# A change to a kernel

A Trainium2 kernel in raw Bass. Each change is traced through the code before it is run; then its result is given, and at the end why.

## The inputs

From the reference program:

~~~python
kernel_name = 'mk_vit_tower_d1_tok_img1024_r4_f737c2'
~~~

The reference program's inputs, by name, type and shape:

~~~text
x: float32 [16, 3, 256, 256]
L0_tok_scharr: float32 [2, 1, 3, 3]
L0_attn_w_in: float32 [1336, 256]
L0_attn_w_out: float32 [256, 512]
L0_attn_dt_bias: float32 [8]
L0_attn_D: float32 [8]
L0_ffn_shared_w1: float32 [1024, 256]
L0_ffn_shared_w2: float32 [256, 1024]
L0_ffn_experts_w1: float32 [8, 1024, 256]
L0_ffn_experts_w2: float32 [8, 256, 1024]
L0_ffn_gate_w: float32 [8, 256]
~~~

## The kernel

This version passes the check below. Parts that the changes do not touch are left out, as marked.

~~~python
import concourse.bass as bass
from concourse import mybir
from contextlib import ExitStack
import numpy as np
F32, F16, I32 = mybir.dt.float32, mybir.dt.float16, mybir.dt.int32
ACT = mybir.ActivationFunctionType
ALU = mybir.AluOpType
AX = mybir.AxisListType
P = 128
NIMG, W = 16, 256
NT = NIMG * W // P
NTOK = NIMG * W
NH, HD, R, NS = 8, 64, 32, 128
DI = NH * HD
NE, HID = 8, 1024
UNIT = 2 * HID * W // P
# ... lines 17 to 23 stand in the diff
WI = C_M + NM
K_ID, K_UP, K_UNI, K_S, K_IO, K_TI, K_PH, K_TOK, K_END = 0, 128, 384, 512, 896, 904, 1032, 1160, 1192
GRAY = (0.2989, 0.587, 0.114)
MAGIC = 1.5 * 2.0 ** 23
S_U, S_W = 64.0, 256.0
S_OG = 16.0
# ... lines 30 to 32 left out
S_FX, S_FW, S_FH = 64.0, 1024.0, 256.0
# ... lines 34 to 37 left out
NHALF = 2 * NX
NEARLY = 1 + NE - NRES
# ... lines 40 to 44 left out
    def take(self, n, dt):
        cols = n * (1 if dt == F16 else 2)
        cols += cols % 2
        for a in self.areas:
            if a[1] + cols <= a[0].shape[1]:
                v = a[0][:, a[1]:a[1] + cols]
                a[1] += cols
                return v if dt == F16 else v.bitcast(dt)
        raise MemoryError(f"no room for {cols * 2} bytes: {[x[0].shape[1] - x[1] for x in self.areas]}")
def build(nc, x, consts, taps, edge_taps, w_in, w_out, bias_row, d_row, w_gate, w_ffn, slot_init, out):
    root = ExitStack()
    with root:
        ff = [root.enter_context(nc.sbuf_tensor(n, [P, (NE + 1) * UNIT], F16)) for n in ("ffn_hi", "ffn_lo")]
        scratch = root.enter_context(nc.sbuf_tensor("scratch", [P, 32000], F16))
        psum = [root.enter_context(nc.psum_tensor(f"bank{i}", [P, 512], F32)) for i in range(8)]
        h_dram = nc.dram_tensor("h_sum", (NTOK + T, W), F32).ap()
        xd = nc.dram_tensor("x_rows", (NTOK + T, W), F32).ap()
        sd = nc.dram_tensor("slot_table", (P * NHALF, 2), F32).ap()
        keep = Arena([scratch[:, 0:2600]])
        ident = keep.take(P, F32)
        logits = keep.take(NT * NE, F32)
# ... lines 66 to 72 stand in the diff
        rest = scratch[:, 2600:32000]
        mix = Arena([rest] + [f[:, NEARLY * UNIT:(NE + 1) * UNIT] for f in ff])
        m = dict(
            h_dram=h_dram, xd=xd, sd=sd, slot_init=slot_init, ident=ident, logits=logits, tok_no=tok_no, slots=slots,
            pairs=pairs, tile_expert=tile_expert, iota_e=iota_e, tri=tri, ones=ones, ff=ff, psum=psum, rest=rest)
# ... lines 78 to 81 left out
        setup_block(nc, m, x, consts, taps, edge_taps, w_in, w_out, bias_row, d_row, w_gate)
        mixer_block(nc, m, x, w_ffn)
        expert_block(nc, m, consts, w_ffn, out)
def mixer_memory(a, m):
    m["wi"] = [a.take(KC * WI, F16).rearrange("p (k n) -> p k n", k=KC) for _ in range(2)]
# ... lines 87 to 93 left out
    m["wg"] = a.take(KC * NE, F32).rearrange("p (k e) -> p k e", k=KC)
# ... lines 95 to 104 left out
    m["uT"] = [a.take(2 * W, F16).rearrange("p (k t) -> p k t", k=KC) for _ in range(2)]
# ... lines 106 to 125 left out
    m["xnT"] = a.take(2 * W, F32).rearrange("p (k t) -> p k t", k=KC)
    m["stage"] = a.take(NEARLY * UNIT // NIMG, F32)
# ... lines 128 to 135 left out
def setup_block(nc, m, x, consts, taps, edge_taps, w_in, w_out, bias_row, d_row, w_gate):
    with ExitStack() as ctx:
        sem = lambda n: ctx.enter_context(nc.semaphore(n))
# ... lines 139 to 154 left out
        n_wi = KC * WI
        parts = [(i * 1024, min(n_wi, (i + 1) * 1024)) for i in range(3)]
        assert parts[-1][1] == n_wi
        block = ctx.enter_context(nc.Block(name="setup"))
        @block.sync
        def _(sp):
            load_image(sp, m, x, 0)
            sp.dma_start(c_a[:, :], consts[:, 0:1024]).then_inc(s_const, 16)
            sp.dma_start(c_b[:, 0:K_END - 1024], consts[:, 1024:K_END]).then_inc(s_const, 16)
            sp.wait_ge(s_zero, 2)
            sp.dma_start(tapb, taps.rearrange("(o n) -> o n", o=1).to_broadcast([P, 18])).then_inc(s_const, 16)
            for q in range(3):
                sp.dma_start(etap[32 * q:32 * q + 3, :], edge_taps).then_inc(s_const, 16)
            sp.dma_start(m["bias_row"], bias_row.rearrange("(o n) -> o n", o=1).to_broadcast([P, NM])).then_inc(s_const, 16)
            sp.dma_start(m["d_row"], d_row.rearrange("(o n) -> o n", o=1).to_broadcast([P, NH])).then_inc(s_const, 16)
# ... lines 170 to 174 left out
        def _(act):
            for i, (a, b) in enumerate(parts):
# ... lines 177 to 179 left out
            nc.scalar.activation(m["greyf"], m["ximg"][:, 0], ACT.Copy, scale=GRAY[0]).then_inc(s_g0, 1)
            act.wait_ge(s_grey, 1)
            act.wait_ge(s_zero, 4)
            nc.scalar.activation(m["grey"][0][:, :, 1:W + 1], m["greyf"], ACT.Copy, scale=S_G).then_inc(s_yh, 1)
            act.wait_ge(s_wi, 64)
            for i, (a, b) in enumerate(parts):
                nc.scalar.activation(wi_flat[0][:, a:b], wstage[i][:, 0:b - a], ACT.Copy, scale=S_W).then_inc(s_hi, 1)
            nc.scalar.activation(wo_flat[0], wstage_o, ACT.Copy, scale=S_W).then_inc(s_hi, 1)
        @block.vector
        def _(dve):
# ... lines 190 to 195 left out
            STT = nc.vector.scalar_tensor_tensor
            dve.wait_ge(s_g0, 1)
            STT(m["greyf"], m["ximg"][:, 1], GRAY[1], m["greyf"], ALU.mult, ALU.add).then_inc(s_g1, 1)
            dve.wait_ge(s_g1, 1)
            STT(m["greyf"], m["ximg"][:, 2], GRAY[2], m["greyf"], ALU.mult, ALU.add).then_inc(s_grey, 1)
            dve.wait_ge(s_yh, 1)
            STT(m["grey"][1][:, :, 1:W + 1], m["greyf"], S_G, m["grey"][0][:, :, 1:W + 1], ALU.mult,
                ALU.subtract).then_inc(s_yl, 1)
# ... lines 204 to 208 left out
            nc.vector.tensor_copy(m["iota_e"], c_a[:, K_IO:K_IO + NE]).then_inc(s_zero, 1)
            nc.vector.tensor_copy(m["phase"], c_b[:, K_PH - 1024:K_PH - 1024 + P]).then_inc(s_zero, 1)
            nc.vector.tensor_copy(m["tok_no"], c_b[:, K_TOK - 1024:K_TOK - 1024 + NT]).then_inc(s_zero, 1)
            n = 0
            for ch in range(2):
                for dx in range(3):
                    for dy in range(3):
# ... lines 216 to 219 left out
                        else:
                            dve.wait_ge(s_band, n)
                            nc.vector.scalar_tensor_tensor(bandf[:, ch, dx, :], shift, tap, bandf[:, ch, dx, :],
                                                           ALU.mult, ALU.add).then_inc(s_band, 1)
# ... lines 224 to 227 left out
            nc.vector.scalar_tensor_tensor(m["band"][1].rearrange("p c d n -> p (c d n)"),
                                           bandf.rearrange("p c d n -> p (c d n)"), S_T,
                                           m["band"][0].rearrange("p c d n -> p (c d n)"),
                                           ALU.mult, ALU.subtract).then_inc(s_band, 1)
# ... lines 232 to 234 left out
            for mt, y in ((0, P - 1), (1, 0)):
                for q in range(3):
                    rows, cols = slice(32 * q, 32 * q + 3), slice(2 * mt, 2 * mt + 2)
                    o = m["edge_band"][rows, mt, :, y]
                    if q < 2:
                        nc.vector.tensor_copy(o, etap_hi[rows, cols]).then_inc(s_edge, 1)
                    else:
                        nc.vector.scalar_tensor_tensor(o, etap[rows, cols], S_T, etap_hi[rows, cols], ALU.mult,
                                                       ALU.subtract).then_inc(s_edge, 1)
        m["low_parts"] = [(wi_flat[1][:, a:b], wstage[i][:, 0:b - a], wi_flat[0][:, a:b]) for i, (a, b) in enumerate(parts)]
        m["low_parts"].append((wo_flat[1], wstage_o, wo_flat[0]))
def load_image(sp, m, x, b):
    sp.dma_start(m["ximg"].rearrange("p c m w -> p (c m) w"),
                 x[bass.ds(b * 768, 768), :].rearrange("(n p) w -> p n w", p=P)).then_inc(m["grey_sems"][0], 16)
def copy_halo(sp, m):
    for mt, row in ((0, 0), (1, P - 1)):
# ... lines 251 to 254 left out
def split3(pe, out, a, b, start, stop):
    pe.matmul(out, a[0], b[0], start=start, stop=False, skip_group_check=True)
    pe.matmul(out, a[0], b[1], start=False, stop=False, skip_group_check=True)
    return pe.matmul(out, a[1], b[0], start=False, stop=stop, skip_group_check=True)
def mixer_block(nc, m, x, w_ffn):
    with ExitStack() as ctx:
        sem = lambda n: ctx.enter_context(nc.semaphore(n))
# ... lines 262 to 297 left out
        def wait(eng, s, v):
            if not isinstance(v, int) or v > 0:
                eng.wait_ge(s, v)
# ... lines 301 to 306 left out
        def program(eng, pieces):
            def step(s, p):
                for name in ORDER:
                    if name not in pieces:
                        continue
                    ahead = {"A": 2, "B": 1, "C": 0, "D": -1}[STAGE.get(name, "B")]
                    if isinstance(s, int) and not 0 <= s + ahead < NIMG:
                        continue
                    if name in ("grey", "split") and isinstance(s, int) and s == -2:
                        continue
                    pieces[name](s + ahead, (p + ahead) % 2)
# ... lines 318 to 327 left out
        def _(sp):
            def slice_(b):
                sp.dma_start(m["stage"], w_ffn[:, bass.ds(b * n_stage, n_stage)]).then_inc(s_wst, 16)
# ... lines 331 to 342 left out
            def px(b, p):
# ... lines 344 to 346 left out
                for lo, hi in SHIFT:
                    sp.dma_start(xp[lo + 1:hi + 1, :, :], xs[lo:hi, :, :]).then_inc(s_prev, 16)
# ... lines 349 to 356 left out
            for d in (m["xd"], m["h_dram"]):
                for k in range(2):
                    sp.dma_start(d[NTOK + k * P:NTOK + (k + 1) * P, :], m["zero"]).then_inc(s_xfill, 16)
# ... lines 360 to 365 left out
        def _(act):
            A = nc.scalar.activation
            def grey(b, p):
                act.wait_ge(s_x, 16 * (b + 1))
                wait(act, s_yl, b)
                A(m["greyf"], m["ximg"][:, 0], ACT.Copy, scale=GRAY[0]).then_inc(s_g0, 1)
            def split(b, p):
                act.wait_ge(s_grey, b + 1)
                wait(act, s_conv, 2 * b)
                A(m["grey"][0][:, :, 1:W + 1], m["greyf"], ACT.Copy, scale=S_G).then_inc(s_yh, 1)
# ... lines 376 to 381 left out
            def h0(b, p):
                act.wait_ge(s_edge, 2 * b + 2)
                wait(act, s_h, b - 1)
                A(m["h0"][p], m["absb"][:, :, 0], ACT.Copy).then_inc(s_h0, 1)
            def uT(b, p):
                act.wait_ge(s_ut, b + 1)
                wait(act, s_pz, 2 * b)
                A(m["uT"][0], R3[:, :].rearrange("p (k t) -> p k t", k=KC), ACT.Copy, scale=S_U).then_inc(s_uh, 1)
            def w(b, p):
                act.wait_ge(s_wst, 16 * (b + 1))
                A(m["ff"][0][:, bass.ds(b * n_stage, n_stage)], m["stage"], ACT.Copy, scale=S_FW).then_inc(s_w1, 1)
            inv = 1.0 / (S_U * S_W)
            def pa(b, p):
# ... lines 395 to 397 left out
                A(m["brcr"], R0[:, :].rearrange("p (c t) -> p c t", c=2), ACT.Copy, scale=inv).then_inc(s_brcr, 1)
                act.wait_ge(s_mi, b + 1)
                A(m["ab"], m["mi"][:, :, 0:2 * NH], ACT.Abs).then_inc(s_ab, 1)
                act.wait_ge(s_ab, b + 1)
                A(m["ex"], m["ab"], ACT.Exp, scale=-1.0).then_inc(s_ex, 1)
                act.wait_ge(s_ex, b + 1)
                A(m["ln"], m["ex"], ACT.Ln, bias=1.0).then_inc(s_ln, 1)
                act.wait_ge(s_pn, b + 1)
                wait(act, s_gp, b)
                A(m["bncn"][0:96], R1[0:96, :].rearrange("p (c t) -> p c t", c=2), ACT.Copy, scale=inv).then_inc(s_bncn, 1)
            def pb(b, p):
                A(m["ttr"], m["mi"][:, :, 2 * NH:3 * NH], ACT.Tanh, scale=0.5).then_inc(s_tt, 1)
                A(m["tan"], m["mi"][:, :, 3 * NH:NM], ACT.Tanh).then_inc(s_ta, 1)
                act.wait_ge(s_pd, b + 1)
                A(m["dec1"], m["pd"], ACT.Exp, scale=-1.0).then_inc(s_al, 1)
            def pc(b, p):
                act.wait_ge(s_q, b + 1)
                A(m["qs"][0], m["qf"], ACT.Copy, scale=S_Q / 2).then_inc(s_qh, 1)
            def px(b, p):
                for mt, bk in ((0, R2), (1, R0)):
                    act.wait_ge(s_px, 2 * b + mt + 1)
                    wait(act, s_og, 2 * (b - 1))
                    A(m["xs"][p][:, mt], bk[:, :], ACT.Copy, scale=inv).then_inc(s_xs, 1)
            def z(mt):
                def piece(b, p):
                    act.wait_ge(s_pz, 2 * b + mt + 1)
                    wait(act, s_sz, 2 * b + mt)
                    A(m["tz"], R2[:, :], ACT.Tanh, scale=0.5 * inv).then_inc(s_tz, 1)
                return piece
            def sin(b, p):
                act.wait_ge(s_fr, b + 1)
                A(m["turn"], m["turn"], ACT.Sin, scale=TWO_PI / S_Q).then_inc(s_sin, 1)
            def cg(b, p):
                act.wait_ge(s_gp, b + 1)
                wait(act, s_full, NH * (b - 1))
                A(m["g0"][p], R3[:, 0:384], ACT.Copy).then_inc(s_g0s, 1)
# ... lines 434 to 451 left out
            def t3(b, p):
                act.wait_ge(s_nt, b + 1)
                wait(act, s_lg, b)
                A(m["xnT"], R1[:, :].rearrange("p (k t) -> p k t", k=KC), ACT.Copy).then_inc(s_ntc, 1)
# ... lines 456 to 459 left out
        def _(pool):
            g = nc.gpsimd
            def rstd(mv, rs, s_in, s_mid, s_out, b):
                pool.wait_ge(s_in, b + 1)
                alone(pool)
                g.tensor_scalar(rs, mv[:, :, 1:2], EPS, None, ALU.add).then_inc(s_mid, 1)
# ... lines 466 to 484 left out
            def bt(b, p):
                pool.wait_ge(s_sin, b + 1)
                wait(pool, s_sc, NH * (b - 1))
                g.tensor_tensor(m["ct"][p], m["turn"].rearrange("p (g t) -> p g t", g=4),
                                m["brcr"][:, 1:2, :].to_broadcast([P, 4, W]), ALU.mult).then_inc(s_ct, 1)
# ... lines 490 to 509 left out
        def _(dve):
            v = nc.vector
            STT, TS, TT = v.scalar_tensor_tensor, v.tensor_scalar, v.tensor_tensor
# ... lines 513 to 529 left out
            def grey(b, p):
                nw(s_g0, b)
                STT(m["greyf"], m["ximg"][:, 1], GRAY[1], m["greyf"], ALU.mult, ALU.add).then_inc(s_g1, 1)
                nw(s_g1, b)
                STT(m["greyf"], m["ximg"][:, 2], GRAY[2], m["greyf"], ALU.mult, ALU.add).then_inc(s_grey, 1)
            def split(b, p):
                nw(s_yh, b)
                STT(m["grey"][1][:, :, 1:W + 1], m["greyf"], S_G, m["grey"][0][:, :, 1:W + 1], ALU.mult,
                    ALU.subtract).then_inc(s_yl, 1)
            def ln1(b, p):
                for mt in range(2):
                    dve.wait_ge(s_abs, 2 * b + mt + 1)
                    TT(m["absb"][:, mt, 0], m["absb"][:, mt, 0], m["absb"][:, mt, 1], ALU.add).then_inc(s_edge, 1)
# ... lines 543 to 547 left out
            def uT(b, p):
                nw(s_uh, b)
                STT(m["uT"][1], R3[:, :].rearrange("p (k t) -> p k t", k=KC), S_U, m["uT"][0], ALU.mult,
                    ALU.subtract).then_inc(s_ul, 1)
            def w(b, p):
                nw(s_w1, b)
                at = bass.ds(b * n_stage, n_stage)
                STT(m["ff"][1][:, at], m["stage"], S_FW, m["ff"][0][:, at], ALU.mult, ALU.subtract).then_inc(s_w2, 1)
            def pa(b, p):
# ... lines 557 to 559 left out
                STT(m["mi"], R3[:, 384:384 + 2 * NM].rearrange("p (m n) -> p m n", m=2), inv,
                    m["bias_row"].rearrange("p (o n) -> p o n", o=1).to_broadcast([P, 2, NM]),
                    ALU.mult, ALU.add).then_inc(s_mi, 1)
                nw(s_mi, b)
                nw(s_ln, b)
                STT(m["sp"], m["mi"][:, :, 0:2 * NH], 0.0, m["ln"], ALU.max, ALU.add).then_inc(s_sp, 1)
                nw(s_sp, b)
                dt = m["sp"][:, :, 0:NH]
                STT(m["pd"], m["sp"][:, :, NH:2 * NH], 1e-4, dt, ALU.max, ALU.mult).then_inc(s_pd, 1)
            def pb(b, p):
# ... lines 570 to 581 left out
                STT(m["pc"][p][1], m["pd"], S_Q, m["pc"][p][0], ALU.mult, ALU.subtract).then_inc(s_pl, 1)
                nw(s_tt, b)
                TS(m["tr"], m["ttr"], 0.5, 0.5, ALU.mult, ALU.add).then_inc(s_tr, 1)
# ... lines 585 to 588 left out
                TT(m["omb"], dt, m["gam"], ALU.subtract).then_inc(s_omb, 1)
# ... lines 590 to 593 left out
            def pc(b, p):
                nw(s_qh, b)
                STT(m["qs"][1], m["qf"], S_Q / 2, m["qs"][0], ALU.mult, ALU.subtract).then_inc(s_ql, 1)
# ... lines 597 to 602 left out
            def z(mt):
                def piece(b, p):
                    dve.wait_ge(s_tz, 2 * b + mt + 1)
                    wait(dve, s_og, 2 * (b - 1))
                    STT(m["sz"][p][:, mt], m["tz"], 1.0, R2[:, :], ALU.add, ALU.mult).then_inc(s_sz, 1)
# ... lines 608 to 613 left out
            def th(b, p):
# ... lines 615 to 618 left out
                for i, bk in ((0, R0), (1, R1)):
                    TS(t3[:, i], bk[:, :], MAGIC * S_Q, -MAGIC * S_Q, ALU.add, ALU.add).then_inc(s_rnd, 1)
# ... lines 621 to 624 left out
            def bt(b, p):
                nw(s_sin, b)
                wait(dve, s_sc, NH * (b - 1))
                TT(m["bt"][p], m["turn"].rearrange("p (g t) -> p g t", g=4),
                   m["brcr"][:, 0:1, :].to_broadcast([P, 4, W]), ALU.mult).then_inc(s_bt, 1)
            def xi(b, p):
                dve.wait_ge(s_xb, 2 * b + 2)
                dve.wait_ge(s_xg, 2 * b + 2)
                TT(m["xin"][p], m["xin"][p], m["xprev"], ALU.add).then_inc(s_xin, 1)
            def pair(j):
                def k(b, p):
                    for i in range(2):
# ... lines 637 to 640 left out
                        TT(G[i][:, 0:384], G[i][:, 0:384], m["g0"][p], ALU.add).then_inc(s_full, 1)
# ... lines 642 to 648 left out
            def half(b, p, hh):
# ... lines 650 to 655 left out
                TT(m["og"][:, :, cols], y, m["xs"][p][:, :, cols], ALU.add).then_inc(s_yd, 1)
                dve.wait_ge(s_yd, 2 * b + hh + 1)
                TT(m["og"][:, :, cols], m["og"][:, :, cols], m["sz"][p][:, :, cols], ALU.mult).then_inc(s_og, 1)
            def t1(b, p):
                for mt in range(2):
                    dve.wait_ge(s_oh, 2 * b + mt + 1)
                    STT(m["ogT"][1][:, mt], (YB, CB)[mt][:, :].rearrange("p (c t) -> p c t", c=4), S_GATED,
                        m["ogT"][0][:, mt], ALU.mult, ALU.subtract).then_inc(s_ol, 1)
            def t2(b, p):
# ... lines 665 to 667 left out
                STT(m["hout"], R3[:, :].rearrange("p (m w) -> p m w", m=2), 1.0 / (S_OG * S_W), m["h0"][p],
                    ALU.mult, ALU.add).then_inc(s_h, 1)
# ... lines 670 to 676 left out
            def lg(b, p):
                dve.wait_ge(s_lg, b + 1)
                v.tensor_copy(m["logits"][:, bass.ds(b * 2 * NE, 2 * NE)], R1[:, 0:2 * NE]).then_inc(s_lgc, 1)
            for lo, w32, hi in m["low_parts"]:
                STT(lo, w32, S_W, hi, ALU.mult, ALU.subtract).then_inc(s_lo, 1)
# ... lines 682 to 685 left out
        def _(pe):
# ... lines 687 to 785 left out
            def pair(j):
                def k(b, p):
                    pc, cum = m["pc"][p], m["cum_t"]
                    if j == 0:
# ... lines 790 to 793 left out
                        pe.wait_ge(s_abs, min(2 * b + 4, 2 * NIMG) if isinstance(b, int) else 2 * b + 4)
                    else:
                        pe.wait_ge(s_dec, NH * b + 2 * j)
                    for i in range(2):
                        o = CB[:, i * W:(i + 1) * W]
                        hd = 2 * j + i
                        col = lambda q, mt: pc[q][:, mt, hd:hd + 1].to_broadcast([P, P])
# ... lines 801 to 832 left out
            def t2(b, p):
                ahead = min(b + 2, NIMG) if isinstance(b, int) else b + 2
                pe.wait_ge(s_g0s, ahead)
                pe.wait_ge(s_cumc, ahead)
                for mt in range(2):
                    pe.wait_ge(s_ol, 2 * b + mt + 1)
                    for c in range(4):
                        last = split3(nc.tensor, R3[:, mt * W:(mt + 1) * W], [t[:, mt, c, :] for t in m["ogT"]],
                                      [w[:, c, :] for w in wo], c == 0, c == 3)
                last.then_inc(s_op, 1)
            def t3(b, p):
                pe.wait_ge(s_xn, 2 * b + 2)
                pe.wait_ge(s_bncn, min(b + 3, NIMG) if isinstance(b, int) else b + 3)
                if isinstance(b, int) and b + 3 > NIMG:
                    pe.wait_ge(s_fr, NIMG)
                    wait(pe, s_lgc, b)
                for k in range(KC):
# ... lines 850 to 853 left out
            def lg(b, p):
                pe.wait_ge(s_ntc, b + 1)
                for mt in range(2):
                    for k in range(KC):
                        last = mm(R1[:, mt * NE:(mt + 1) * NE], m["xnT"][:, k, mt * P:(mt + 1) * P], m["wg"][:, k, :],
                                  start=k == 0, stop=k == KC - 1, skip_group_check=True)
                last.then_inc(s_lg, 1)
            program(pe, dict(conv=conv, turn=turn, pa=pa, px=px, cg=cg, th=th, z0=z(0), z1=z(1), t1=t1, t2=t2, t3=t3, lg=lg,
                             **{f"k{j}": pair(j) for j in range(4)}, **{f"y{j}": pair_y(j) for j in range(4)}))
def route_memory(a, m):
    e3 = lambda ap: ap.rearrange("p (t e) -> p t e", e=NE)
    rt = {n: e3(a.take(NT * NE, F32)) for n in ("eq", "cand", "l2", "hot1", "hot2", "tot", "incl", "pos")}
# ... lines 866 to 874 stand in the diff
    return ap.rearrange("p (t o) -> p t o", o=1).to_broadcast([P, NT, NE])
def _row(ap):
    return ap.rearrange("p (o e) -> p o e", o=1)
def chain(dve, rt, s_step, ins):
    rt["count"] += 1
    ins.then_inc(s_step, 1)
    dve.wait_ge(s_step, rt["count"])
def argmax(nc, dve, rt, m, s_step, src, best, where, hot):
    v = nc.vector
    chain(dve, rt, s_step, v.tensor_reduce(best, src, AX.X, ALU.max))
    chain(dve, rt, s_step, v.tensor_tensor(rt["eq"], src, _col(best), ALU.is_equal))
    chain(dve, rt, s_step, v.scalar_tensor_tensor(rt["cand"], rt["eq"], -float(NE), _row(m["iota_e"]).to_broadcast([P, NT, NE]),
                                                  ALU.mult, ALU.add))
    chain(dve, rt, s_step, v.tensor_reduce(where, rt["cand"], AX.X, ALU.min))
    chain(dve, rt, s_step, v.tensor_tensor(hot, rt["cand"], _col(where), ALU.is_equal))
def route_first(nc, dve, rt, m, s_step):
    argmax(nc, dve, rt, m, s_step, rt["L"], rt["m1"], rt["i1"], rt["hot1"])
    chain(dve, rt, s_step, nc.vector.scalar_tensor_tensor(rt["l2"], rt["hot1"], -1e30, rt["L"], ALU.mult, ALU.add))
def route_second(nc, dve, rt, m, s_step, s_diff, s_chosen):
    v = nc.vector
    argmax(nc, dve, rt, m, s_step, rt["l2"], rt["m2"], rt["i2"], rt["hot2"])
    v.tensor_tensor(rt["gap"], rt["m2"], rt["m1"], ALU.subtract).then_inc(s_diff, 1)
    v.tensor_tensor(rt["chosen"].rearrange("p (t e) -> p t e", e=NE), rt["hot1"], rt["hot2"], ALU.add).then_inc(s_chosen, 1)
    chain(dve, rt, s_step, v.memset(rt["ones32"], 1.0))
def route_gates(nc, dve, rt, m, s_step, s_exp):
# ... lines 900 to 902 left out
    chain(dve, rt, s_step, v.tensor_scalar(rt["den"], rt["egap"], 1.0, None, ALU.add))
    chain(dve, rt, s_step, v.reciprocal(rt["den"], rt["den"]))
# ... lines 905 to 907 left out
        last = v.tensor_copy(m["pairs"][:, :, k, 0], m["tok_no"])
    chain(dve, rt, s_step, last)
def route_ranks(nc, dve, rt, m, s_step, s_sums, PRE, TOT):
    v = nc.vector
    psum3 = lambda bank: bank[:, 0:NT * NE].rearrange("p (t e) -> p t e", e=NE)
    dve.wait_ge(s_sums, 1)
    chain(dve, rt, s_step, v.tensor_copy(rt["tot"], psum3(TOT)))
    for e in range(NE):
        last = v.tensor_tensor_scan(rt["incl"][:, :, e], rt["ones32"], rt["tot"][:, :, e], 0.0, ALU.mult, ALU.add)
    chain(dve, rt, s_step, last)
    chain(dve, rt, s_step, v.tensor_tensor(rt["pos"], rt["incl"], rt["tot"], ALU.subtract))
# ... lines 919 to 931 stand in the diff
        slot, half = rt[f"slot{i + 1}"], rt["half"]
        chain(dve, rt, s_step, v.tensor_tensor(rt["cand"], hot, rt["pos"], ALU.mult))
        chain(dve, rt, s_step, v.tensor_reduce(slot, rt["cand"], AX.X, ALU.add))
        chain(dve, rt, s_step, v.tensor_scalar(half, slot, 1.0 / P, -(P - 1) / (2.0 * P), ALU.mult, ALU.add))
        chain(dve, rt, s_step, v.tensor_scalar(half, half, MAGIC, -MAGIC, ALU.add, ALU.add))
        chain(dve, rt, s_step, v.tensor_scalar(half, half, 1.0 - P * NHALF, None, ALU.mult))
        chain(dve, rt, s_step, v.scalar_tensor_tensor(slot, slot, float(NHALF), half, ALU.mult, ALU.add))
        last = v.tensor_copy(m["slots"][i], slot)
        if i == 0:
            chain(dve, rt, s_step, last)
    last.then_inc(s_slots, 1)
# ... lines 943 to 959 stand in the diff
        s_xg = [sem(f"x_rows_gathered{r}") for r in range(2)]
        s_hb = [sem(f"h_tile_in_then_base_stored{r}") for r in range(2)]
        s_wst = [sem(f"late_weights_in{r}") for r in range(2)]
        s_tx, s_xh, s_xl = sem("xT_psum"), sem("xT_hi"), sem("xT_lo")
        s_l1, s_silu, s_hh, s_hl = sem("hidden_psum"), sem("hidden_silu"), sem("hidden_hi"), sem("hidden_lo")
# ... lines 965 to 967 left out
        s_add, s_copied, s_out = sem("y_added"), sem("rows_copied"), sem("out_stored")
        s_ti, s_step, s_diff, s_exp, s_chosen, s_sums, s_slots, s_table = (sem(n) for n in (
# ... lines 970 to 974 left out
        xT = [[a.take(KC * T, F16).rearrange("p (k t) -> p k t", k=KC) for _ in range(2)] for _ in range(2)]
        hs = [a.take(512, F32) for _ in range(2)]
        hT = [[a.take(HC * T, F16).rearrange("p (c t) -> p c t", c=HC) for _ in range(2)] for _ in range(2)]
# ... lines 978 to 981 left out
        ids = a.take(NHALF, I32)
        gate = a.take(NHALF, F32)
        rt = route_memory(Arena([f[:, NE * UNIT:(NE + 1) * UNIT] for f in m["ff"]]), m)
        H, TX, Y = m["psum"][0:4], m["psum"][4], m["psum"][5]
        PRE, TOT = m["psum"][6], m["psum"][7]
        ff = m["ff"]
        late0 = NEARLY * UNIT
        inv1, inv2 = 1.0 / (S_FX * S_FW), 1.0 / (S_FH * S_FW)
        def wait(eng, s, v):
            if not isinstance(v, int) or v > 0:
# ... lines 992 to 997 stand in the diff
            a, b = -(-lo // 2), hi // 2
            for i in range(lo, min(2 * a, hi)):
                step(i, i % 2)
            if b > a:
                with eng.Fori(a, b) as j:
                    for r in range(2):
                        step(2 * j + r, r)
            for i in range(max(2 * b, 2 * a), hi):
                step(i, i % 2)
        block = ctx.enter_context(nc.Block(name="experts"))
        @block.sync
        def _(sp):
            rows = lambda d, row: d[bass.ds(row, T), :].rearrange("(m p) w -> p m w", p=P)
            def load(i, r, row):
                wait(sp, s_tx, i - 1)
                sp.dma_start(xt[r], rows(m["xd"], row)).then_inc(s_x[r], 16)
            def h_tile(v):
                if 2 <= v < NFIRST + 2:
                    sp.wait_ge(s_hb[v % 2], 32 * (v // 2))
                sp.dma_start(pair(hb[v % 2]), rows(m["h_dram"], v * T)).then_inc(s_hb[v % 2], 16)
            def base_store(v):
                sp.wait_ge(s_y, v + 1)
                sp.dma_start(rows(m["h_dram"], v * T), pair(hb[v % 2])).then_inc(s_hb[v % 2], 16)
            def out_store(v):
                sp.wait_ge(s_y, v + NX + 1)
                sp.dma_start(rows(out, v * T), pair(hb[v % 2])).then_inc(s_out, 16)
            def slice_(k):
                if k >= 2:
                    sp.wait_ge(s_wl, k - 1)
                at = late0 + k * n_w
                sp.dma_start(stage[k % 2], w_ffn[:, at:at + n_w]).then_inc(s_wst[k % 2], 16)
            load(0, 0, 0)
            h_tile(0)
            load(1, 1, T)
# ... lines 1032 to 1038 stand in the diff
                    load(i + 1, (i + 1) % 2, (i + 1) * T)
                base_store(i - 2)
                h_tile(i)
                for k in (2 * (i - 1), 2 * (i - 1) + 1):
                    if k < NSPLIT:
                        slice_(k)
            base_store(S1 - 2)
# ... lines 1046 to 1057 stand in the diff
            out_store(NFIRST)
            sp.wait_ge(s_out, 16)
            h_tile(NFIRST + 2)
            out_store(NFIRST + 1)
            out_store(NFIRST + 2)
            sp.wait_ge(s_copied, 64)
            sp.wait_ge(s_out, 16 * (NSH - NFIRST))
        @block.gpsimd
        def _(pool):
            col = lambda ap, n: bass.IndirectOffsetOnAxis(ap=ap[:, n:n + 1], axis=0)
            def gather(i):
                wait(pool, s_tx, i - 1)
                for h in range(2):
                    pool.indirect_dma_start(xt[i % 2][:, h, :], None, m["xd"], col(ids, 2 * (i - S1) + h)).then_inc(s_xg[i % 2], 16)
            def add(i):
# ... lines 1073 to 1078 stand in the diff
            for t in range(NT):
                for k in range(2):
                    pool.indirect_dma_start(m["sd"], col(m["slots"][k], t), m["pairs"][:, t, k, :], None).then_inc(s_pairs, 16)
            pool.wait_ge(s_pairs, 32 * NT)
            pool.dma_start(tab.rearrange("p j c -> p (j c)"), m["sd"].rearrange("(p j) c -> p (j c)", p=P)).then_inc(s_tab, 16)
            pool.wait_ge(s_tab, 16)
# ... lines 1085 to 1087 left out
            for i in range(S1, S1 + 3):
# ... lines 1089 to 1091 left out
            for i in range(S1, S2):
                if i + 3 < S2:
                    gather(i + 3)
                add(i)
        @block.scalar
        def _(act):
            A = nc.scalar.activation
            def x_hi(i, r):
                wait(act, s_tx, i + 1)
                A(xT[r][0], TX[:, :].rearrange("p (k t) -> p k t", k=KC), ACT.Copy, scale=S_FX).then_inc(s_xh, 1)
            def silu(i, n):
# ... lines 1103 to 1117 stand in the diff
                step(i, r)
                for q in range(2):
                    k = 2 * i - 2 + q
                    wait(act, s_wst[q], 16 * i)
                    A(ff[0][:, bass.ds(k * n_w + late0, n_w)], stage[q], ACT.Copy, scale=S_FW).then_inc(s_wh, 1)
            x_hi(0, 0)
            step(0, 0)
            act.wait_ge(s_diff, 1)
            A(rt["egap"], rt["gap"], ACT.Exp).then_inc(s_exp, 1)
            for i in range(1, 4):
# ... lines 1128 to 1134 stand in the diff
            STT = v_.scalar_tensor_tensor
            def x_lo(i, r):
# ... lines 1137 to 1147 stand in the diff
                wait(dve, s_hb[slot], 16 * uses(v, slot) - (16 + unstored))
                wait(dve, s_l2, i + 1)
                STT(hb[slot], Y[:, :], inv2, hb[slot], ALU.mult, ALU.add).then_inc(s_y, 1)
            def y_sorted(i, r):
                wait(dve, s_l2, i + 1)
                wait(dve, s_add, 32 * i - 32 * (S1 + 1))
                for h in range(2):
                    last = v_.tensor_scalar(ysb[r][:, h, :], Y[:, h * W:(h + 1) * W], gate[:, bass.ds(2 * i - (2 * S1 - h), 1)],
                                            None, ALU.mult)
                last.then_inc(s_y, 1)
            def split(i):
                for q in range(2):
                    k = 2 * i - 2 + q
# ... lines 1161 to 1168 stand in the diff
                front(i, r)
                y_shared(i - 1, i - 1, 1 - r)
# ... lines 1171 to 1178 stand in the diff
            front(0, 0)
            route_second(nc, dve, rt, m, s_step, s_diff, s_chosen)
            front(1, 1)
            route_ranks(nc, dve, rt, m, s_step, s_sums, PRE, TOT)
            route_offsets(nc, dve, rt, m, s_step)
# ... lines 1184 to 1188 left out
            route_table(nc, dve, rt, m, s_step, s_ti, s_table)
            tiles(dve, splitting, 3, n_splitting)
            tiles(dve, shared, n_splitting, S1)
            front(S1, S1 % 2)
            y_shared(S1 - 1, S1 - 1, (S1 - 1) % 2)
# ... lines 1194 to 1210 stand in the diff
                else:
                    wait(pe, s_x[r], 8 * uses(i, r))
            def transposed(i, r):
                wait(pe, s_xl, i)
                for k in range(KC):
                    for mt in range(2):
                        last = nc.tensor.transpose(TX[:, k * T + mt * P:k * T + (mt + 1) * P],
# ... lines 1218 to 1222 left out
            def tx_gathered(i, r):
                wait(pe, s_xg[r], 16 * i + (32 - 16 * (S1 + (r - S1) % 2)))
                transposed(i, r)
            def l1(i, r, u):
                wait(pe, s_xl, i + 1)
                for n in range(4):
                    wait(pe, s_silu, 4 * i + (n - 3))
                    for c in range(2):
                        for k in range(KC):
                            w = [f[:, bass.ds(u + (k * HID + (2 * n + c) * P), P)] for f in ff]
# ... lines 1233 to 1244 stand in the diff
            def shared(i, r):
# ... lines 1246 to 1256 stand in the diff
            l1(1, 1, 0)
            tx(2, 0)
# ... lines 1259 to 1281 stand in the diff
    c[i, K_ID + i] = 1
    c[:, K_UP:K_UP + P] = i[:, None] <= i[None, :]
    c[:, K_UP + P:K_UP + W] = 1
    c[:, K_UNI:K_UNI + P] = i[:, None] < i[None, :]
    for dy in range(3):
        c[:, K_S + dy * P:K_S + (dy + 1) * P] = (i[:, None] == i[None, :] + dy - 1)
    c[:, K_IO:K_IO + NE] = np.arange(NE)
    c[:, K_TI:K_TI + P] = np.arange(P)
    c[:, K_TOK:K_TOK + NT] = i[:, None] + P * np.arange(NT)
    c[0, K_PH:K_PH + P] = np.where((i // R) % 2 == 0, 0.25 * S_Q, 0.0)
    return c
def _slot_init():
    c = np.zeros((P, NHALF, 2), np.float32)
    c[:, :, 0] = NTOK + np.arange(P)[:, None] + P * (np.arange(NHALF) % 2)[None, :]
    return c.reshape(P, NHALF * 2)
def kernel(x, L0_tok_scharr, L0_attn_w_in, L0_attn_w_out, L0_attn_dt_bias, L0_attn_D, L0_ffn_shared_w1,
# ... lines 1298 to 1302 left out
    wi = np.asarray(L0_attn_w_in).T
# ... lines 1304 to 1308 left out
    for a, b in zip(w1, w2):
        ffn += [chunks(np.asarray(a).T), chunks(np.asarray(b).T)]
    zeros = np.zeros(NM - NH, np.float32)
    arrays = {
        "x": asc(np.asarray(x).reshape(-1, W)),
        "consts": _constants(),
# ... lines 1315 to 1317 left out
        "w_out": asc(chunks(np.asarray(L0_attn_w_out).T)),
        "bias_row": asc(np.concatenate([np.asarray(L0_attn_dt_bias), zeros])),
        "d_row": asc(np.asarray(L0_attn_D)),
        "w_gate": asc(chunks(np.asarray(L0_ffn_gate_w).T).reshape(P, KC, NE)),
# ... lines 1322 to 1327 left out
    out = nc.dram_tensor("out", (NTOK, W), F32, kind="ExternalOutput").ap()
# ... lines 1329 to 1331 left out
~~~

## The check

Each version is built for the chip and then run in the instruction-level simulator with its race detector on. The run must end, and the outputs must be finite and agree with the reference within bounds. A version can fail by a data race, a semaphore race, a deadlock, NaN or inf, wrong values, a read of memory that it has not written, or a refusal by the build. The simulator fills memory that was never written with NaN and refuses most reads of bytes that still belong to an earlier tile.

## Change 1, to the kernel above

~~~diff
--- before.py
+++ after.py
@@ -17,7 +17,10 @@
 KC, HC = W // P, HID // P
 T = 2 * P
 NSH = NTOK // T
-NX = (2 * NTOK + NE * (T - 1)) // T
+NFULL = (2 * NTOK - NE * (T - 1) + T - 1) // T
+NPART = (2 * NTOK - NFULL * T + NE * (P - 1)) // P
+NX = NFULL + -(-NPART // 2)
+NU = NFULL + 2 * (NX - NFULL)
 C_BR, C_CR, C_BN, C_CN = 0, 128, 256, 352
 C_X, C_Z, C_M = 448, 960, 1472
 NM = 3 * NH + R
@@ -66,7 +69,7 @@
         tok_no = keep.take(NT, F32)
         slots = [keep.take(NT, I32) for _ in range(2)]
         pairs = keep.take(4 * NT, F32).rearrange("p (t k c) -> p t k c", k=2, c=2)
-        tile_expert = keep.take(NX, I32)
+        tile_expert = keep.take(NU, I32)
         iota_e = keep.take(NE, F32)
         tri = keep.take(P, F16)
         ones = keep.take(P, F16)
@@ -866,9 +869,9 @@
     rt["L"] = e3(m["logits"])
     rt["chosen"] = a.take(NT * NE, F16)
     rt.update({n: a.take(NT, F32) for n in ("m1", "m2", "i1", "i2", "gap", "egap", "den", "slot1", "slot2", "half", "ones32")})
-    rt.update({n: a.take(NE, F32) for n in ("n_tiles", "ends", "off")})
-    rt["tile_no"], rt["n_past"] = a.take(NX, F32), a.take(NX, F32)
-    rt["past"] = a.take(NX * NE, F32).rearrange("p (t e) -> p t e", e=NE)
+    rt.update({n: a.take(NE, F32) for n in ("n_full", "full_ends", "full_rows", "n_part", "part_ends", "jump")})
+    rt["tile_no"], rt["n_past"] = a.take(NU, F32), a.take(NU, F32)
+    rt["past"] = a.take(NU * NE, F32).rearrange("p (t e) -> p t e", e=NE)
     rt["count"] = 0
     return rt
 def _col(ap):
@@ -919,13 +922,32 @@
     chain(dve, rt, s_step, v.tensor_tensor(rt["pos"], psum3(PRE), rt["pos"], ALU.add))
 def route_offsets(nc, dve, rt, m, s_step):
     v = nc.vector
-    chain(dve, rt, s_step, v.tensor_scalar(rt["n_tiles"], rt["incl"][:, NT - 1, :], 1.0 / T, (T - 1) / (2.0 * T), ALU.mult,
-                                           ALU.add))
-    chain(dve, rt, s_step, v.tensor_scalar(rt["n_tiles"], rt["n_tiles"], MAGIC, -MAGIC, ALU.add, ALU.add))
-    chain(dve, rt, s_step, v.tensor_tensor_scan(rt["ends"], rt["ones32"][:, 0:NE], rt["n_tiles"], 0.0, ALU.mult, ALU.add))
-    chain(dve, rt, s_step, v.tensor_tensor(rt["off"], rt["ends"], rt["n_tiles"], ALU.subtract))
-    chain(dve, rt, s_step, v.scalar_tensor_tensor(rt["pos"], _row(rt["off"]).to_broadcast([P, NT, NE]), float(T), rt["pos"],
-                                                  ALU.mult, ALU.add))
+    step = lambda ins: chain(dve, rt, s_step, ins)
+    rounded = lambda t: step(v.tensor_scalar(t, t, MAGIC, -MAGIC, ALU.add, ALU.add))
+    over = lambda ap: _row(ap).to_broadcast([P, NT, NE])
+    full, ends, rows, part, part_ends, jump = (rt[n] for n in (
+        "n_full", "full_ends", "full_rows", "n_part", "part_ends", "jump"))
+    counts = rt["incl"][:, NT - 1, :]
+    step(v.tensor_scalar(full, counts, 1.0 / T, -(T - 1) / (2.0 * T), ALU.mult, ALU.add))
+    rounded(full)
+    step(v.tensor_tensor_scan(ends, rt["ones32"][:, 0:NE], full, 0.0, ALU.mult, ALU.add))
+    step(v.tensor_tensor(rows, ends, full, ALU.subtract))
+    step(v.tensor_scalar(rows, rows, float(NFULL), None, ALU.min))
+    step(v.tensor_scalar(ends, ends, float(NFULL), None, ALU.min))
+    step(v.tensor_tensor(full, ends, rows, ALU.subtract))
+    step(v.scalar_tensor_tensor(part, full, -float(T), counts, ALU.mult, ALU.add))
+    step(v.tensor_scalar(part, part, 1.0 / P, (P - 1) / (2.0 * P), ALU.mult, ALU.add))
+    rounded(part)
+    step(v.tensor_tensor_scan(part_ends, rt["ones32"][:, 0:NE], part, 0.0, ALU.mult, ALU.add))
+    step(v.tensor_tensor(jump, part_ends, part, ALU.subtract))
+    step(v.tensor_scalar(jump, jump, float(P), float(NFULL * T), ALU.mult, ALU.add))
+    step(v.scalar_tensor_tensor(jump, ends, -float(T), jump, ALU.mult, ALU.add))
+    step(v.tensor_scalar(full, full, float(T), None, ALU.mult))
+    step(v.tensor_scalar(rows, rows, float(T), None, ALU.mult))
+    step(v.tensor_tensor(rt["cand"], rt["pos"], over(full), ALU.is_ge))
+    step(v.tensor_tensor(rt["cand"], rt["cand"], over(jump), ALU.mult))
+    step(v.tensor_tensor(rt["pos"], rt["pos"], over(rows), ALU.add))
+    step(v.tensor_tensor(rt["pos"], rt["pos"], rt["cand"], ALU.add))
 def route_slots(nc, dve, rt, m, s_step, s_slots):
     v = nc.vector
     for i, hot in enumerate((rt["hot1"], rt["hot2"])):
@@ -943,17 +965,21 @@
 def route_table(nc, dve, rt, m, s_step, s_ti, s_table):
     v = nc.vector
     dve.wait_ge(s_ti, 16)
-    chain(dve, rt, s_step, v.tensor_tensor(rt["past"], rt["tile_no"].rearrange("p (t o) -> p t o", o=1).to_broadcast([P, NX, NE]),
-                                           _row(rt["ends"]).to_broadcast([P, NX, NE]), ALU.is_ge))
+    for lo, hi, ends in ((0, NFULL, rt["full_ends"]), (NFULL, NU, rt["part_ends"])):
+        n = hi - lo
+        last = v.tensor_tensor(rt["past"][:, lo:hi], rt["tile_no"][:, 0:n].rearrange("p (t o) -> p t o", o=1).to_broadcast([P, n, NE]),
+                               _row(ends).to_broadcast([P, n, NE]), ALU.is_ge)
+    chain(dve, rt, s_step, last)
     chain(dve, rt, s_step, v.tensor_reduce(rt["n_past"], rt["past"], AX.X, ALU.add))
     chain(dve, rt, s_step, v.tensor_scalar(rt["n_past"], rt["n_past"], NE - 1.0, None, ALU.min))
     chain(dve, rt, s_step, v.tensor_scalar(rt["n_past"], rt["n_past"], float(UNIT), float(UNIT), ALU.mult, ALU.add))
-    v.tensor_copy(m["tile_expert"][:, 0:NX], rt["n_past"]).then_inc(s_table, 1)
+    v.tensor_copy(m["tile_expert"][:, 0:NU], rt["n_past"]).then_inc(s_table, 1)
 def expert_block(nc, m, consts, w_ffn, out):
     with ExitStack() as ctx:
         sem = lambda n: ctx.enter_context(nc.semaphore(n))
         n_all = NSH + NX
         S1, S2 = NFIRST, NFIRST + NX
+        SP = S1 + NFULL
         n_w = NRES * UNIT // NSPLIT
         n_splitting = NSPLIT // 2 + 1
         s_x = [sem(f"x_tile_in{r}") for r in range(2)]
@@ -992,6 +1018,11 @@
                 eng.wait_ge(s, v)
         def alone(eng):
             eng.sem_inc(s_on, 1)
+        def hidden(t, n, paired):
+            if paired:
+                c, h = 4 * (n % 2), n // 2
+                return t[:, c:c + 4, h * P:(h + 1) * P]
+            return t[:, 2 * n:2 * n + 2, :]
         def uses(i, r):
             return i + (2 - r % 2)
         def tiles(eng, step, lo, hi):
@@ -1032,7 +1063,7 @@
             slice_(0)
             h_tile(1)
             slice_(1)
-            sp.dma_start(rt["tile_no"], consts[:, K_TI:K_TI + NX]).then_inc(s_ti, 16)
+            sp.dma_start(rt["tile_no"], consts[:, K_TI:K_TI + NU]).then_inc(s_ti, 16)
             load(2, 0, 2 * T)
             for i in range(2, S1):
                 if i + 1 < S1:
@@ -1046,12 +1077,12 @@
             base_store(S1 - 1)
             load(S2, S2 % 2, (S2 - NX) * T)
             load(S2 + 1, (S2 + 1) % 2, (S2 + 1 - NX) * T)
+            load(S2 + 2, S2 % 2, (S2 + 2 - NX) * T)
             sp.wait_ge(s_add, 32 * NX)
             h_tile(NFIRST)
             h_tile(NFIRST + 1)
             n = NFIRST * T // 16
             early = lambda d: d[0:NFIRST * T, :].rearrange("(q n) w -> q (n w)", q=16)
-            load(S2 + 2, S2 % 2, (S2 + 2 - NX) * T)
             for k in range(4):
                 c = slice(k * (n // 4) * W, (k + 1) * (n // 4) * W)
                 sp.dma_start(early(out)[:, c], early(m["h_dram"])[:, c]).then_inc(s_copied, 16)
@@ -1073,6 +1104,8 @@
                 pool.wait_ge(s_y, i + 1)
                 wait(pool, s_add, 32 * (i - S1))
                 for h in range(2):
+                    if h and i >= SP:
+                        pool.wait_ge(s_add, 32 * (i - S1) + 16)
                     pool.indirect_dma_start(m["h_dram"], col(ids, 2 * (i - S1) + h), ysb[i % 2][:, h, :], None,
                                             compute_op=ALU.add).then_inc(s_add, 16)
             pool.wait_ge(s_slots, 1)
@@ -1103,15 +1136,15 @@
                 wait(act, s_l1, 4 * i + (n + 1))
                 wait(act, s_hl, 4 * i + (n - 1))
                 A(hs[n % 2], H[n][:, :], ACT.Silu, scale=inv1).then_inc(s_silu, 1)
-            def h_hi(i, r, n):
+            def h_hi(i, r, n, paired):
                 wait(act, s_silu, 4 * i + (n + 1))
                 wait(act, s_l2, i - 1)
-                A(hT[r][0][:, 2 * n:2 * n + 2, :], hs[n % 2].rearrange("p (c t) -> p c t", c=2), ACT.Copy,
+                A(hidden(hT[r][0], n, paired), hs[n % 2].rearrange("p (c t) -> p c t", c=4 if paired else 2), ACT.Copy,
                   scale=S_FH).then_inc(s_hh, 1)
-            def step(i, r):
+            def step(i, r, paired=False):
                 for n in range(4):
                     silu(i, n)
-                    h_hi(i, r, n)
+                    h_hi(i, r, n, paired)
                 if not isinstance(i, int) or i + 1 < n_all:
                     x_hi(i + 1, 1 - r)
             def splitting(i, r):
@@ -1128,7 +1161,9 @@
                 splitting(i, i % 2)
             act.wait_ge(s_table, 1)
             tiles(act, splitting, 4, n_splitting)
-            tiles(act, step, n_splitting, n_all)
+            tiles(act, step, n_splitting, SP)
+            tiles(act, lambda i, r: step(i, r, True), SP, S2)
+            tiles(act, step, S2, n_all)
         @block.vector
         def _(dve):
             v_ = nc.vector
@@ -1137,11 +1172,11 @@
                 wait(dve, s_xh, i + 1)
                 STT(xT[r][1], TX[:, :].rearrange("p (k t) -> p k t", k=KC), S_FX, xT[r][0], ALU.mult,
                     ALU.subtract).then_inc(s_xl, 1)
-            def h_lo(i, r):
+            def h_lo(i, r, paired):
                 for n in range(4):
                     wait(dve, s_hh, 4 * i + (n + 1))
-                    c = slice(2 * n, 2 * n + 2)
-                    STT(hT[r][1][:, c, :], hs[n % 2].rearrange("p (c t) -> p c t", c=2), S_FH, hT[r][0][:, c, :],
+                    hi, lo = (hidden(t, n, paired) for t in hT[r])
+                    STT(lo, hs[n % 2].rearrange("p (c t) -> p c t", c=4 if paired else 2), S_FH, hi,
                         ALU.mult, ALU.subtract).then_inc(s_hl, 1)
             def y_shared(i, v, slot):
                 unstored = 16 if isinstance(v, int) and v - 2 >= NFIRST else 0
@@ -1161,8 +1196,8 @@
                     wait(dve, s_wh, k + 1)
                     at = bass.ds(k * n_w + late0, n_w)
                     STT(ff[1][:, at], stage[q], S_FW, ff[0][:, at], ALU.mult, ALU.subtract).then_inc(s_wl, 1)
-            def front(i, r):
-                h_lo(i, r)
+            def front(i, r, paired=False):
+                h_lo(i, r, paired)
                 if not isinstance(i, int) or i + 1 < n_all:
                     x_lo(i + 1, 1 - r)
             def shared(i, r):
@@ -1171,8 +1206,8 @@
             def splitting(i, r):
                 shared(i, r)
                 split(i)
-            def sorted_(i, r):
-                front(i, r)
+            def sorted_(i, r, paired=False):
+                front(i, r, paired)
                 y_sorted(i - 1, 1 - r)
             x_lo(0, 0)
             route_first(nc, dve, rt, m, s_step)
@@ -1194,17 +1229,21 @@
             dve.wait_ge(s_ids, 2)
             for i in range(S1 + 1, S1 + 4):
                 sorted_(i, i % 2)
-            tiles(dve, sorted_, S1 + 4, S2 + 1)
+            tiles(dve, sorted_, S1 + 4, SP)
+            tiles(dve, lambda i, r: sorted_(i, r, True), SP, S2)
+            sorted_(S2, S2 % 2)
             for i in range(S2 + 1, n_all):
                 front(i, i % 2)
                 y_shared(i - 1, i - 1 - NX, (i - 1 - NX) % 2)
             y_shared(n_all - 1, NSH - 1, (NSH - 1) % 2)
         @block.tensor
         def _(pe):
-            def unit_of(i):
-                if isinstance(i, int) and not S1 <= i < S2:
-                    return 0
-                return pe.value_load(m["tile_expert"][0:1, bass.ds(i - S1, 1)], min_val=0, max_val=NE * UNIT)
+            def expert(n):
+                return pe.value_load(m["tile_expert"][0:1, bass.ds(n, 1)], min_val=0, max_val=NE * UNIT)
+            def full_unit(i):
+                return expert(i - S1)
+            def part_units(i):
+                return [expert(2 * i - (2 * SP - NFULL - h)) for h in range(2)]
             def x_ready(i, r):
                 if isinstance(i, int) and i >= S2:
                     wait(pe, s_x[r], 16 * len([k for k in (*range(S1), *range(S2, i + 1)) if k % 2 == r]))
@@ -1233,12 +1272,23 @@
                             last = split3(nc.tensor, H[n][:, c * T:(c + 1) * T], w, [t[:, k, :] for t in xT[r]], k == 0,
                                           k == KC - 1)
                     last.then_inc(s_l1, 1)
-            def l2(i, r, u):
+            def l1_parts(i, r, units):
+                wait(pe, s_xl, i + 1)
+                for n in range(4):
+                    wait(pe, s_silu, 4 * i + (n - 3))
+                    u, h = units[n // 2], n // 2
+                    for c in range(4):
+                        for k in range(KC):
+                            w = [f[:, bass.ds(u + (k * HID + (4 * (n % 2) + c) * P), P)] for f in ff]
+                            last = split3(nc.tensor, H[n][:, c * P:(c + 1) * P], w,
+                                          [t[:, k, h * P:(h + 1) * P] for t in xT[r]], k == 0, k == KC - 1)
+                    last.then_inc(s_l1, 1)
+            def l2(i, r, units):
                 wait(pe, s_hl, 4 * i + 4)
                 wait(pe, s_y, i)
                 for mt in range(2):
                     for c in range(HC):
-                        w = [f[:, bass.ds(u + (KC * HID + c * W), W)] for f in ff]
+                        w = [f[:, bass.ds(units[mt] + (KC * HID + c * W), W)] for f in ff]
                         last = split3(nc.tensor, Y[:, mt * W:(mt + 1) * W], [t[:, c, mt * P:(mt + 1) * P] for t in hT[r]],
                                       w, c == 0, c == HC - 1)
                 last.then_inc(s_l2, 1)
@@ -1246,11 +1296,15 @@
                 l1(i, r, 0)
                 if not isinstance(i, int) or i + 1 < n_all:
                     tx(i + 1, 1 - r)
-                l2(i - 1, 1 - r, 0)
+                l2(i - 1, 1 - r, [0, 0])
             def sorted_(i, r):
-                l1(i, r, unit_of(i))
+                l1(i, r, full_unit(i))
                 tx_gathered(i + 1, 1 - r)
-                l2(i - 1, 1 - r, unit_of(i - 1))
+                l2(i - 1, 1 - r, [full_unit(i - 1)] * 2)
+            def parts(i, r):
+                l1_parts(i, r, part_units(i))
+                tx_gathered(i + 1, 1 - r)
+                l2(i - 1, 1 - r, part_units(i - 1))
             tx(0, 0)
             l1(0, 0, 0)
             tx(1, 1)
@@ -1259,23 +1313,29 @@
             pe.wait_ge(s_chosen, 1)
             nc.tensor.matmul(PRE[:, 0:NT * NE], m["tri"], rt["chosen"], start=True, stop=True)
             nc.tensor.matmul(TOT[:, 0:NT * NE], m["ones"], rt["chosen"], start=True, stop=True).then_inc(s_sums, 1)
-            l2(0, 0, 0)
+            l2(0, 0, [0, 0])
             tiles(pe, shared, 2, S1 - 1)
             l1(S1 - 1, (S1 - 1) % 2, 0)
-            l2(S1 - 2, S1 % 2, 0)
+            l2(S1 - 2, S1 % 2, [0, 0])
             tx_gathered(S1, S1 % 2)
             pe.wait_ge(s_table, 1)
             pe.wait_ge(s_wl, NSPLIT)
-            sorted_(S1, S1 % 2)
-            tiles(pe, sorted_, S1 + 1, S2 - 1)
-            l1(S2 - 1, (S2 - 1) % 2, unit_of(S2 - 1))
+            l1(S1, S1 % 2, full_unit(S1))
+            tx_gathered(S1 + 1, (S1 + 1) % 2)
+            l2(S1 - 1, (S1 - 1) % 2, [0, 0])
+            tiles(pe, sorted_, S1 + 1, SP)
+            l1_parts(SP, SP % 2, part_units(SP))
+            tx_gathered(SP + 1, (SP + 1) % 2)
+            l2(SP - 1, (SP - 1) % 2, [full_unit(SP - 1)] * 2)
+            tiles(pe, parts, SP + 1, S2 - 1)
+            l1_parts(S2 - 1, (S2 - 1) % 2, part_units(S2 - 1))
             tx(S2, S2 % 2)
-            l2(S2 - 2, S2 % 2, unit_of(S2 - 2))
+            l2(S2 - 2, S2 % 2, part_units(S2 - 2))
             l1(S2, S2 % 2, 0)
             tx(S2 + 1, (S2 + 1) % 2)
-            l2(S2 - 1, (S2 - 1) % 2, unit_of(S2 - 1))
+            l2(S2 - 1, (S2 - 1) % 2, part_units(S2 - 1))
             tiles(pe, shared, S2 + 1, n_all)
-            l2(n_all - 1, (n_all - 1) % 2, 0)
+            l2(n_all - 1, (n_all - 1) % 2, [0, 0])
 def _constants():
     c = np.zeros((P, K_END), np.float32)
     i = np.arange(P)
~~~

### Trace

1. Hunks in order.
- Constants: `NX` becomes `NFULL` plus half of `NPART`, and `NU` is new.
- `tile_expert`, `tile_no`, `n_past` and `past` are sized by `NU`. Six small arrays replace `n_tiles`, `ends` and `off`.
- `route_offsets` is rewritten, and `route_table` uses two ranges.
- `SP` and `hidden` are new.
- Sync: the `tile_no` load has `NU` columns, and `load(S2 + 2...)` moves up.
- Pool: `add` gains a wait on `s_add`.
- Scalar and vector: `h_hi`, `h_lo`, `step`, `front` and `sorted_` get `paired`, and the `tiles` ranges are split.
- Tensor: `full_unit`, `part_units`, `l1_parts`, `parts` and `l2` with two units are new, and the call sequence changes.

2. Numbers. `NTOK` = 4096, `T` = 256, `NE` = 8. `NFULL` = (8192 − 2040 + 255)//256 = 6407//256 = 25. `NPART` = (8192 − 6400 + 1016)//128 = 2808//128 = 21. `NX` = 25 + 11 = 36 and `NU` = 47. The old `NX` was 10232//256 = 39. `NSH` = 16, so `n_all` goes from 55 to 52. The sync tail stores three late tiles and waits for `16 * (NSH - NFIRST)`, so `NFIRST` = 13: `S1` = 13, `SP` = 38, `S2` = 49 (formerly 52). The parities of `NX`, `S2` and `n_all` all flip.

3. Do 25 full tiles always exist? The sum of floor(c/256) is at least 6152/256, so at least 25. Clipping the prefix at 25 then leaves 1792 rows, at most 21 parts in 22 places. The greatest slot is below 6400 + 21·128 = 9088, under 128·72 = 9216.

4. Roundings. For `full`, c = 256k + 255 gives k + 0.498, which rounds to k; remainder 0 gives k − 0.498, also k. For `part`, remainder 1 gives 0.504 → 1 and remainder 0 gives 0.496 → 0. A rank past the full rows becomes pos + 256·rows + 6400 + 128·(parts before) − 256·ends. Since ends = rows + full, that is 6400 + 128·(parts before) + pos − 256·full, as intended. `jump` is formed before `full` is scaled, and every step is chained on `s_step`.

5. Table. Places 0..24 compare with `full_ends`, 25..46 with `part_ends` from `tile_no` 0..21. Place 46 can exceed every end; it counts 8 and is clipped to 7. The two comparisons write disjoint ranges, with the chain on the later one. `part_units` indexes 2(i − 38) + 25 + h: i = 38 gives 25, 26 and i = 48 gives 45, 46.

6. Space. Route: eight 512-column arrays fill one 4096-column area. The rest needs 256 + 704 + 96 + 188 + 752 = 1996 columns of the second. `tile_expert` grows by 16 columns; the listed `keep` takes stay near 1600 of 2600.

7. Layout of a paired tile. `l1_parts` puts chunk 4(n%2) + c of half n//2 into `H[n][:, c*P:(c+1)*P]`. `hidden` for n = 0, 1, 2, 3 gives chunks 0–3 and 4–7 of half 0, then the same of half 1. That agrees with the `c=4` view of `hs` and with `l2` reading `mt*P`. Could a new `start` in one bank spoil an earlier group? The Trainium skill's PSUM page says `first_mm` clears bits and not data; each group ends before the next opens, so finished sums stay.

8. Accumulation. Two halves of a paired tile may name one token. The DMA page says an accumulate's read and write can lose another's update unless a semaphore is waited for. For i ≥ 38 the wait `32 * (i - S1) + 16` lies between the halves, and all earlier adds have already been waited for, so only the first half can supply that 16.

9. Moved load. `load(51, 1, ...)` waits `s_tx` ≥ 50, meaning the transpose of tile 49 is done, so `xt[1]` is free. Tile 49's transpose needs `load(49)` and the work before it, not the late `h_tile` calls, so no cycle arises here.

10. `tiles` with the new ends. In `tiles(act, splitting, 4, n_splitting)` and the calls up to `SP` the parity falls either way, harmlessly, as a tile i + 1 follows. Vector range 17..37 gives 17 alone, then loop 9..18. Range 38..48 gives loop 19..23, then 48 alone. The vector tail 50, 51 is a Python `range`, so its guard `i + 1 < n_all` works.

11. Tensor tail: `tiles(pe, shared, S2 + 1, n_all)`. Formerly (53, 55): a = 27, b = 27, so 53 and 54 ran as Python integers and no loop was made. Now (50, 52): a = 25, b = 26. The first range is empty, `b > a` holds, and `eng.Fori(25, 26)` runs `step(2 * j + r, r)` for 50 and 51 with a loop value.

12. Does a guard still hold there? `shared` has `if not isinstance(i, int) or i + 1 < n_all: tx(i + 1, 1 - r)`, true for any loop value. For i = 50, `tx(51, 1)` is reached. `x_ready` takes its special count only when `isinstance(i, int) and i >= S2`; otherwise it waits `8 * uses(i, r)` on `s_x[1]`, 8·(51 + 1) = 416. The interior of `tx` is left out, but `x_ready` is the printed source of that wait.

13. How high does `s_x[1]` go? Sync loads of odd tiles are 1, 3, 5, 7, 9, 11, 49 and 51, eight of 16 each: 128. Gathers raise `s_xg`, not `s_x`. So 416 is never reached and the tensor queue stops. Even past this, i = 51 would call `tx(52, 0)` for a tile nobody loads.

14. Scalar tail: `tiles(act, step, S2, n_all)` = (49, 52): 49 alone, then loop 25..25 for 50 and 51. With a loop value, `step` calls `x_hi(i + 1, ...)` for 52, which waits `s_tx` ≥ 53 where only 52 transposes are meant. Formerly `n_all` = 55 left tile 54 as an integer, and the guard skipped this. That is a second stall.

15. Weighing. Routing, halves, added DMA wait and moved load hold. The even `n_all` puts the last tiles inside a hardware loop, where integer-only guards are void; the tensor engine then waits for 416 on a semaphore that ends at 128, on every schedule. The only doubt is whether a one-trip `Fori` yields a plain integer, which the printed lines do not suggest. The forecast is a hang near the end of the expert block.

Verdict before the run: it deadlocks (chance of passing: 9 in 100).

### Result

The version passed the check. It also gave the right result on a Trainium2 chip.

## Why change 1 passed

A near version failed with a data race:

~~~text
RaceCondition: Single-core race (core 0)
READ(h_sum) without proper synchronization with prior op WRITE(h_sum) that updates y_added to 848, but this READ only waited on y_added >= 832. Both are SDMA packets (numbered per (queue, engine) ring, over the whole run, in the order their producers registered them): prior is packet #177 on SWDGE queue 0 (qPoolDynamic) engine 1; current is packet #178 on SWDGE queue 0 (qPoolDynamic) engine 1: same ring (engine 1), but no packet from #177 up to (not including) #178 carries DMB, and a bit on the later packet itself orders nothing before it. Remedy: DMB on the earlier packet (or one between them [cut]
[cut]
~~~

From that version to this one:

~~~diff
--- before.py
+++ after.py
@@ -1105,4 +1105,6 @@
                 wait(pool, s_add, 32 * (i - S1))
                 for h in range(2):
+                    if h and i >= SP:
+                        pool.wait_ge(s_add, 32 * (i - S1) + 16)
                     pool.indirect_dma_start(m["h_dram"], col(ids, 2 * (i - S1) + h), ysb[i % 2][:, h, :], None,
                                             compute_op=ALU.add).then_inc(s_add, 16)
~~~

The easiest place to break is `add` on a paired tile. Its two halves may belong to different experts, and a token chosen by both can then occur in both. Each half is an accumulating DMA on `h_dram`. The rule comes from the DMA skill page: an accumulate reads its destination and writes it later, and waiting for the earlier DMA's full semaphore increment orders the next one's read and write after that write; sharing its engine and queue does not. The line that keeps it is `pool.wait_ge(s_add, 32 * (i - S1) + 16)`.

The near version lacks it. With `S1` = 13, the old wait is 832 = 32·26, so tile 39, the second paired tile. Its first half raises the count to 848. The second half's read had waited only for 832, as the message says, and shared SWDGE engine 1's ring with the write. With the line it waits for 848, and no other add is pending to supply the 16.

Full tiles need no such wait. Both halves serve one expert, and a token's two choices are different experts because `l2` masks the first. Padding rows differ by half in `_slot_init`.

The tail also holds: the pass implies that the one-trip `Fori(25, 26)` lets the integer guards act, likely because the builder gives a constant index.

The trace in hindsight. Steps 11 to 14 went wrong. They assumed that `with eng.Fori(a, b) as j:` always yields a runtime value, and so that `isinstance(i, int)` fails for tiles 50 and 51. The arithmetic is right: a runtime index would wait for 416 on a semaphore that ends at 128. The passing version nevertheless finished, in the simulator and on the chip, so those waits cannot have been issued; a one-trip loop most likely becomes plain Python integers. That builder rule was never checked. Step 15 named the doubt, then dismissed it as something the printed lines do not suggest, which was no evidence.

The printed code gave a hint: three explicit late loads match `x_ready`'s integer count exactly, six odd early tiles plus 49 and 51, 8·16 = 128. Step 14's claimed second stall on the scalar engine rests on the same assumption, and the passing version does not have it. The earlier kernel made no one-trip loop there: its scalar loop ran on to tile 53 and left 54 as an integer.

Step 8 correctly closed the real risk.

To carry over. When a change lets two accumulating DMAs name the same row, check for a wait on the first one's full increment between them. When new bounds leave a hardware loop with one trip, establish whether the builder gives it a constant index before calling integer-only guards void.
